# A change to a kernel

A Trainium2 kernel in raw Bass. Each change is traced through the code before it is run; then its result is given, and at the end why.

## The inputs

From the reference program:

~~~python
kernel_name = 'mk_seq_preln_d4_jaxref_r8_4e0b3b'
~~~

The reference program's inputs, by name, type and shape:

~~~text
L0_attn_x: float32 [16, 512, 128]
L0_attn_qkv_w: float32 [128, 384]
L0_attn_qkv_b: float32 [384]
L0_attn_out_w: float32 [128, 128]
L0_attn_out_b: float32 [128]
L0_attn_norm1_w: float32 [128]
L0_attn_norm2_w: float32 [128]
L0_attn_mlp_w1: float32 [128, 512]
L0_attn_mlp_b1: float32 [512]
L0_attn_mlp_w2: float32 [512, 128]
L0_attn_mlp_b2: float32 [128]
L0_ffn_W_r: float32 [128, 128]
L0_ffn_W_k: float32 [128, 128]
L0_ffn_W_v: float32 [128, 128]
L0_ffn_mu_r: float32 [128]
L0_ffn_mu_k: float32 [128]
L1_attn_Wq: float32 [128, 16, 64]
L1_attn_Wkv_down: float32 [128, 32]
L1_attn_Wk_up: float32 [32, 16, 64]
L1_attn_Wv_up: float32 [32, 16, 64]
L1_attn_Wout: float32 [16, 64, 128]
L1_ffn_router_w0: float32 [128, 32]
L1_ffn_wg0: float32 [32, 128, 64]
L1_ffn_wu0: float32 [32, 128, 64]
L1_ffn_wd0: float32 [32, 64, 128]
L1_ffn_router_w1: float32 [128, 32]
L1_ffn_wg1: float32 [32, 128, 64]
L1_ffn_wu1: float32 [32, 128, 64]
L1_ffn_wd1: float32 [32, 64, 128]
L2_attn_Wq: float32 [128, 128]
L2_attn_bq: float32 [128]
L2_attn_Wk: float32 [128, 128]
L2_attn_bk: float32 [128]
L2_attn_Wv: float32 [128, 128]
L2_attn_bv: float32 [128]
L2_attn_Wo: float32 [128, 128]
L2_attn_bo: float32 [128]
L2_ffn_router_w: float32 [8, 128]
L2_ffn_expert_weights: float32 [8, 128, 128]
L3_attn_norm_w: float32 [128]
L3_attn_in_proj_w: float32 [772, 128]
L3_attn_conv_w: float32 [512, 4]
L3_attn_conv_b: float32 [512]
L3_attn_dt_bias: float32 [4]
L3_attn_A_log: float32 [4]
L3_attn_D_param: float32 [4]
L3_attn_gate_w: float32 [256]
L3_attn_out_proj_w: float32 [128, 256]
L3_ffn_gamma1: float32 [128]
L3_ffn_Wq: float32 [128, 128]
L3_ffn_bq: float32 [128]
L3_ffn_Wdown: float32 [128, 64]
L3_ffn_bdown: float32 [64]
L3_ffn_Wup: float32 [64, 256]
L3_ffn_bup: float32 [256]
L3_ffn_Wo: float32 [128, 128]
L3_ffn_bo: float32 [128]
L3_ffn_gamma2: float32 [128]
L3_ffn_Wg: float32 [128, 8]
L3_ffn_bg: float32 [8]
L3_ffn_We: float32 [8, 128, 128]
~~~

## The kernel

This version passes the check below. Parts that the changes do not touch are left out, as marked.

~~~python
from contextlib import ExitStack
import numpy as np
import concourse.bass as bass
from concourse import mybir
ALU = mybir.AluOpType
ACT = mybir.ActivationFunctionType
AX = mybir.AxisListType.X
F32 = mybir.dt.float32
BF16 = mybir.dt.bfloat16
U32 = mybir.dt.uint32
I32 = mybir.dt.int32
SEQS, T, D = 16, 512, 128
TAPS = 4
PAD = TAPS - 1
P = 128
NT = T // P
PAIR = (0, 1)
H = 16
DH = D // H
HG = 4
LAT = 32
HD1 = 64
NE1, HID = 32, 64
NE2 = 8
DI, NH3, HP3 = 256, 4, 64
NEG = -1e30
LAYERS = 8
GROUPS, CHOICES = 2, 2
SLOTS_OF_SEQ = CHOICES * NT * GROUPS
BLOCK = 2 * P
BLOCKS = SEQS * T * CHOICES // BLOCK + NE1
REGION = BLOCK + SEQS * T
SPARE = CHOICES * NT * len(PAIR) * P
# ... lines 34 to 40 stand in the diff
        def sb(name, shape, dt=F32):
            return ctx.enter_context(nc.sbuf_tensor(name, shape, dt))
        def pair_sb(name, shape, dt=F32):
            return [sb(f"{name}{q}", shape, dt) for q in PAIR]
        resident = [name for name in dram if name not in SETUP_ONLY + EXPERTS_ONLY]
        W = {name: sb("w_" + name, list(dram[name].shape), dram[name].dtype)[:] for name in resident}
        absorbed_q = sb("absorbed_q", [P, HG, P])
        absorbed_o = sb("absorbed_o", [P, HG, P])
        neg_a = sb("neg_a", [P, NH3])
        one_minus_mu = sb("one_minus_mu", [P, 2])
        minus_half = sb("minus_half", [P, NT])
        taps_in = sb("taps_in", [P, TAPS, 4 * P])
        X = pair_sb("x", [P, NT, D])
        A = pair_sb("a", [P, NT, D])
        B = pair_sb("b", [P, NT, D])
        HR = pair_sb("hres", [P, NT, D])
        F = pair_sb("f", [P, PAD + T])
# ... lines 58 to 60 left out
        SSQ = pair_sb("ssq", [P, NT])
        RS = pair_sb("rs", [P, NT])
        VE = pair_sb("ve", [P, NT])
# ... lines 64 to 67 left out
        back = sb("back", [P, len(PAIR), 2 * SLOTS_OF_SEQ])
# ... lines 69 to 74 left out
        def cut(q, at, *shape):
            n = int(np.prod(shape))
            assert at + n <= 7168
            v = arena[q][:, at:at + n]
            names = " ".join("abc"[:len(shape)])
            kw = {k: s for k, s in zip("abc", shape)}
            return v.rearrange(f"p ({names}) -> p {names}", **kw) if len(shape) > 1 else v
        twin = [ctx.enter_context(nc.psum_tensor(f"twin{i}", [P, 2, 512], F32)) for i in range(4)]
        bank = [twin[i // 2][:, i % 2] for i in range(8)]
        def pb(q, b):
            return bank[4 * q + b]
        def pb3(q, b, n=4):
            return bank[4 * q + b].rearrange("p (t d) -> p t d", t=n)
# ... lines 88 to 198 left out
        mo_fb = [cut(q, 2656, 2, T) for q in PAIR]
# ... lines 200 to 202 left out
        ma_xd = [cut(q, 3584, NT, DI) for q in PAIR]
        ma_z = [cut(q, 4608, NT, DI) for q in PAIR]
# ... lines 205 to 215 stand in the diff
        ex_out = [cut(0, 4096 + T * i, T) for i in range(3)]
        ex_w = [cut(1, 4096 + T * i, 2, 2 * P) for i in range(3)]
# ... lines 218 to 222 left out
        ex_back = flat[:, 1280:1792].rearrange("p (s c) -> p s c", s=SEQS)
# ... lines 224 to 227 left out
        ex_delta = flat[:, 2832:2896].rearrange("p (g e) -> p g e", g=GROUPS)
        ex_found = flat[:, 2896:2912]
# ... lines 230 to 236 stand in the diff
            nc.vector.sem_clear(range(numbers[0], numbers[-1] + 1))
            nc.all_engine_barrier()
# ... lines 239 to 248 left out
        def fetch_rows(pool, sg, numbers):
            for m in numbers:
                q, n = divmod(m, SLOTS_OF_SEQ)
                pool.indirect_dma_start(got[q][:, n], None, sorted_y,
                                        bass.IndirectOffsetOnAxis(ap=back[:, q, n:n + 1].bitcast(U32), axis=0)
                                        ).then_inc(sg["m_got"], 16)
        for first, last in PARTS:
            if first == L1_EXPERTS + 1:
                sg = Signals()
                with nc.Block(no_gpsimd_drain=True) as block:
                    @block.sync
# ... lines 260 to 265 stand in the diff
                        sp.wait_ge(sg["e_starts_out"], 16)
                        sp.dma_start(start_row, starts.rearrange("p v -> (p v)").unsqueeze(0)
                                     ).then_inc(sg["e_start_row"], 16)
                        sp.wait_ge(sg["e_start_row"], 16)
                        sp.wait_ge(sg["m_sent"], 16 * 2 * SLOTS_OF_SEQ)
                        sp.wait_ge(setup["fronts_clear"], 16 * GROUPS)
                        of_block = [sp.alloc_register(f"start_of_block{i}") for i in range(4)]
                        for u in range(UNITS + STORE_LAG):
                            v = u - STORE_LAG
                            if v >= 0:
                                sp.wait_ge(sg["e_y"], v + 1)
# ... lines 277 to 279 left out
                            if u < UNITS:
                                sp.load(of_block, start_row[0:1, 4 * u:4 * (u + 1)])
                                if u >= AHEAD:
                                    sp.wait_ge(sg["e_turn"], u - AHEAD + 1)
# ... lines 284 to 288 left out
                                                 ).then_inc(sg[f"e_in{u % AHEAD}"], 16)
                        for i in range(3):
# ... lines 291 to 299 stand in the diff
                        pool.wait_ge(sg["m_sent"], 16 * 2 * SLOTS_OF_SEQ)
# ... lines 301 to 375 left out
                    def _(dve):
                        chain = [0]
                        def done(ins):
                            chain[0] += 1
                            ins.then_inc(sg["dve_order"], 1)
                            dve.wait_ge(sg["dve_order"], chain[0])
# ... lines 382 to 429 left out
                        for u in range(UNITS + 1):
# ... lines 431 to 437 left out
                            if u >= 1:
# ... lines 439 to 442 left out
                                dve.tensor_copy(ex_out[v % 3].rearrange("p (b c) -> p b c", b=2),
# ... lines 444 to 458 stand in the diff
                                sp.wait_ge(sg["m_x"], q + 1)
                                dst = kept_x[bass.ds(pair, 1), q].rearrange("b (t p) d -> p (b t) d", p=P)
                                sp.dma_start(dst, X[q][:]).then_inc(sg["m_kept"], 16)
                            for q in PAIR:
                                sp.wait_ge(sg["m_routed"], q + 1)
                                dst = routes[bass.ds(pair, 1), q].rearrange("b p c -> p (b c)")
                                sp.dma_start(dst, routed[:, q]).then_inc(sg["m_kept"], 16)
# ... lines 466 to 472 stand in the diff
                            for g in range(HG):
                                for s, rows4 in enumerate((at_k4, at_q4)):
                                    if (q, g, s) == (0, 0, 1):
                                        continue
                                    if g == 0:
                                        sp.wait_ge(sg["l2_roped"], 2 * q + s + 1)
                                    if (q, g, s) == (0, 1, 1):
                                        sp.wait_ge(sg["l2_roped"], 2)
                                    for j in range(HG):
# ... lines 482 to 492 stand in the diff
                        def mask(tag, c, u):
# ... lines 494 to 506 left out
                        def l1_masks():
# ... lines 508 to 510 left out
                            def split(c):
# ... lines 512 to 517 left out
                                pool.tensor_tensor(rest[0], value, parts[:, :, :, 0],
                                                   ALU.subtract).then_inc(sg["l1_part"], 1)
# ... lines 520 to 522 left out
                                pool.tensor_tensor(rest[1], rest[0], parts[:, :, :, 1],
                                                   ALU.subtract).then_inc(sg["l1_part"], 1)
                                pool.wait_ge(sg["l1_part"], 5 * c + 4)
                                pool.tensor_copy(parts[:, :, :, 2], rest[1]).then_inc(sg["l1_part"], 1)
                            for c in range(-2, QUARTETS + 1):
# ... lines 528 to 545 stand in the diff
                                        pool.tensor_scalar(VE[q][:], MV[q][:, :, 1], 1.0, kind[1], ALU.mult,
# ... lines 547 to 551 left out
                                    pool.tensor_tensor(RS[q][:], VE[q][:], minus_half[:],
                                                       ALU.pow).then_inc(sg["rstd_ready"], 1)
# ... lines 554 to 556 left out
                            if layer == L1_ATTENTION:
                                pool.wait_ge(sg["m_sent"], 16 * 2 * SLOTS_OF_SEQ)
# ... lines 559 to 566 stand in the diff
                    @block.vector
                    def _(dve):
# ... lines 569 to 571 left out
                        def done(ins):
                            chain[0] += 1
                            ins.then_inc(sg["dve_order"], 1)
                            dve.wait_ge(sg["dve_order"], chain[0])
                        def rstd():
                            norm[0] += 1
                            dve.wait_ge(sg["rstd_ready"], norm[0])
# ... lines 579 to 594 left out
                        def rms_stats(q, src, sq):
                            done(dve.tensor_tensor(sq, src, src, ALU.mult))
                            dve.tensor_reduce(SSQ[q][:], sq, AX, ALU.add).then_inc(sg["stats_ready"], 1)
                        def rms_apply(q, src, dst, ready):
                            rstd()
                            for t in range(NT):
                                i = dve.tensor_scalar(dst[:, t], src[:, t], RS[q][:, t:t + 1], None, ALU.mult)
                            i.then_inc(sg[ready], 1)
# ... lines 603 to 859 left out
                        def l2_attention():
                            for q in PAIR:
                                add_experts(q)
# ... lines 863 to 868 stand in the diff
                                    dve.scalar_tensor_tensor(at_kq[q][s], pb(q, s), W[bias], W["l2_rope_k"], ALU.add,
# ... lines 870 to 872 left out
                                va = at_va[q][:, :, 0:H * (DH + 1)].rearrange("p t (h c) -> p t h c", h=H)
                                dve.tensor_tensor(va[:, :, :, 0:DH], pb3(q, 2).rearrange("p t (h c) -> p t h c", h=H),
# ... lines 875 to 894 stand in the diff
                                layernorm_apply(q, "n_a")
                            def find(q):
                                lg = mo_lg[q][:, 0:NT, 0:NE2]
# ... lines 898 to 920 left out
                            def experts(q, numbers):
                                for e in numbers:
                                    gated_input(q, e, NE2 * q + e, "n", NE2 * q + e - 1)
# ... lines 924 to 940 left out
                        def l3_mamba():
# ... lines 942 to 1016 left out
                            for q in PAIR:
                                done(dve.tensor_tensor(ma_y[q], ma_y[q], ma_z[q], ALU.mult))
                                done(dve.tensor_tensor(ma_xd[q], ma_y[q], ma_y[q], ALU.mult))
                                dve.tensor_reduce(SSQ[q][:], ma_xd[q], AX, ALU.add).then_inc(sg["stats_ready"], 1)
                                done(dve.tensor_tensor(X[q][:], X[q][:], A[q][:], ALU.add))
                            for q in PAIR:
                                rms_apply(q, ma_y[q], ma_y[q], "l3_y")
                            for q in PAIR:
# ... lines 1025 to 1069 stand in the diff
                                dve.wait_ge(sg["f_gate_mm"], q + 1)
                                done(dve.tensor_tensor(lg, pb(q, 1)[:, 0:NT * NE2].rearrange("p (t e) -> p t e", t=NT),
                                                       W["l3f_bg"].unsqueeze(1).broadcast_to([P, NT, NE2]), ALU.add))
                                done(dve.tensor_reduce(red, lg, AX, ALU.max))
                                dve.tensor_tensor(lg, lg, red.unsqueeze(2).broadcast_to([P, NT, NE2]),
                                                  ALU.subtract).then_inc(sg["f_gate"], 1)
                            def gate_weights(q):
                                lg = mo_lg[q][:, 0:NT, 0:NE2]
                                red = mo_w[q][:, 0, 0:NT]
                                dve.wait_ge(sg["f_gexp"], q + 1)
                                done(dve.tensor_reduce(red, lg, AX, ALU.add))
                                done(dve.reciprocal(red, red))
# ... lines 1082 to 1118 stand in the diff
                        top = [0]
                        def to_f(q, wait, n, ready, scale=1.0, b=0):
                            act.wait_ge(sg[wait], n)
                            act.activation(F[q][:, PAD:], pb(q, b), ACT.Copy, scale=scale).then_inc(sg[ready], 1)
# ... lines 1123 to 1245 left out
                        def l2_attention():
# ... lines 1247 to 1255 left out
                            to_f(1, "l2_turn", 2, "l2_f", b=3)
                            act.wait_ge(sg["l2_roped"], 2)
                            for j in range(HG):
# ... lines 1259 to 1266 stand in the diff
                                           ACT.Copy).then_inc(sg[tag + "_ct"], 1)
                        def l2_moe():
# ... lines 1269 to 1273 left out
                        def l3_mamba():
# ... lines 1275 to 1282 left out
                            for q in PAIR:
# ... lines 1284 to 1295 left out
                                act.activation(sm[:, 9], sm[:, 6], ACT.Exp).then_inc(sg["l3_edec"], 1)
                            n = 0
                            for t in range(NT):
                                for q in PAIR:
# ... lines 1300 to 1302 left out
                                    act.activation(PR[q][:], pb(q, 0), ACT.Exp).then_inc(sg["l3_decay"], 1)
                                    n += 1
                            for q in PAIR:
                                for c in range(2):
# ... lines 1307 to 1331 stand in the diff
                        def turn(q, src, wait, n, ready, b=0):
# ... lines 1333 to 1336 left out
                        def tokens_by(q, b, w, width):
                            for t in range(NT):
                                i = pe.matmul(pb(q, b)[:, t * width:(t + 1) * width],
                                              F[q][:, PAD + t * P:PAD + (t + 1) * P], w, start=True, stop=True)
                            return i
# ... lines 1342 to 1711 left out
                        def l2_attention():
# ... lines 1713 to 1728 left out
                            for q in PAIR:
                                pe.wait_ge(sg["l2_y"], 2 * HG)
                                for t in range(NT):
                                    for j in range(HG):
                                        i = pe.matmul(pb3(q, 1)[:, t], at_y[q][j][:, t * P:(t + 1) * P],
# ... lines 1734 to 1739 stand in the diff
                                    pe.wait_ge(sg[tag + "_fb"], NE2 * q + e - 1)
# ... lines 1741 to 1743 left out
                            if e >= 1:
                                pe.wait_ge(sg[tag + "_fb"], NE2 * q + e)
# ... lines 1746 to 1767 left out
                        def l3_mamba():
# ... lines 1769 to 1852 left out
                            for q in PAIR:
                                pe.wait_ge(sg["l3_yt"], 2 * (q + 1))
                                for t in range(NT):
                                    for c in range(2):
# ... lines 1857 to 1863 stand in the diff
                                pe.wait_ge(sg["f_f"], q + 1)
                                pe.matmul(pb(q, 0)[0:64], W["l3f_wd"], F[q][:, PAD:], start=True,
                                          stop=True).then_inc(sg["f_down_mm"], 1)
                                tokens_by(q, 1, W["l3f_wq"], D).then_inc(sg["f_q_mm"], 1)
                                pe.wait_ge(sg["f_dt"], q + 1)
                                for t in range(NT):
                                    o = pb3(q, 2 + t // 2, 2)[:, t % 2]
                                    pe.matmul(o, ht_dt[q][0:64, t * P:(t + 1) * P], W["l3f_wup"], start=True, stop=False,
# ... lines 1872 to 1905 stand in the diff
TILES_OF = ((3,), (2,), (1, 0))
# ... lines 1907 to 1947 left out
    first = NE1 * REGION + P * (n // GROUPS)[None, :] + i[:, None]
# ... lines 1949 to 1954 left out
def kernel(**inputs):
# ... lines 1956 to 2023 left out
    dram = {k: nc.dram_tensor(k, v.shape, mybir.dt.from_np(v.dtype), kind="ExternalInput").ap() for k, v in a.items()}
    x = np.ascontiguousarray(g["L0_attn_x"]).reshape(SEQS // 2, 2, T, D)
    x_in = nc.dram_tensor("x_in", x.shape, F32, kind="ExternalInput").ap()
# ... lines 2027 to 2035 stand in the diff
    return run(nc, [a], core_ids=[0]).results[0]["x_out"].reshape(SEQS, T, D)
~~~

## The check

Each version is built for the chip and then run in the instruction-level simulator with its race detector on. The run must end, and the outputs must be finite and agree with the reference within bounds. A version can fail by a data race, a semaphore race, a deadlock, NaN or inf, wrong values, a read of memory that it has not written, or a refusal by the build. The simulator fills memory that was never written with NaN and refuses most reads of bytes that still belong to an earlier tile. The race detector takes semaphore waits and drains, with what follows from them, as order. Queue order serves between TensorE's matmuls and transposes, except in the row-tile case below; on another engine it does not order a compute instruction's write after an earlier compute instruction's read, whatever the distance. It also counts as data races, when nothing orders them, two engines on one PSUM bank and 32-partition quadrant, reads included; two matmuls from different row tiles of one tiling mode into one bank and quadrant; and two Pool instructions in which different Q7 cores both read or both write the same 16 partitions, the cores being counted from each operand's start partition. A wait on an engine's compute instruction covers its earlier compute instructions. Most reads of SBUF or PSUM bytes last written under another tensor's name are refused, padding included.

## Change 1, to the kernel above

~~~diff
--- before.py
+++ after.py
@@ -34,7 +34,7 @@
 UNITS = BLOCKS
 AHEAD = 6
 STORE_LAG = 9
-PARTS = ((0, 4), (4, 8))
+PARTS = ((0, 4), (4, 8), (8, 9))
 L1_ATTENTION, L1_EXPERTS, L2_ATTENTION = 2, 3, 4
 def program(nc, dram, x_in, out, sorted_x, sorted_y, kept_x, routes, returns, starts):
     with ExitStack() as ctx:
@@ -205,11 +205,18 @@
         ma_y = [cut(q, 5632, NT, DI) for q in PAIR]
         ma_sm = [cut(q, 6656, 16, 16) for q in PAIR]
         ma_tmp = [cut(q, 6912, DI) for q in PAIR]
-        ht_q = [cut(q, 0, NT, D) for q in PAIR]
-        ht_pr = [cut(q, 512, 2048) for q in PAIR]
-        ht_sc = [cut(q, 2560, NT, H, H) for q in PAIR]
-        ht_o = [cut(q, 3584, NT, D) for q in PAIR]
-        ht_sm = [cut(q, 4096, 2, NT * H) for q in PAIR]
+        spent = W["mo_wgu"]
+        ht_q = [W["l0_wo4"], absorbed_q[:]]
+        ht_o = ht_q
+        ht_kv = [W["l0_cs_feat"].rearrange("p s (u c) -> p (s u) c", u=2),
+                 spent[:, 7168:8192].rearrange("p (t c) -> p t c", t=NT)]
+        ht_sc = [spent[:, 1024 * q:1024 * (q + 1)].rearrange("p (t h g) -> p t h g", t=NT, h=H) for q in PAIR]
+        ht_pr = [spent[:, 2048 * (i + 1):2048 * (i + 2)] for i in range(2)]
+        ht_sm = [spent[:, 6144 + 128 * q:6272 + 128 * q].rearrange("p (s c) -> p s c", s=2) for q in PAIR]
+        ht_norm = [spent[:, 6400 + 12 * q:6412 + 12 * q].rearrange("p (s t) -> p s t", s=3) for q in PAIR]
+        ht_f = [absorbed_o[:].rearrange("p g d -> p (g d)"), spent[:, 6424:6936]]
+        ht_x = [W["l0_w1"].rearrange("p (t d) -> p t d", t=NT), W["l0_w2"]]
+        ht_res = [W["l0_wk4"], W["l0_wq4"]]
         ht_dt = [cut(q, 4224, T) for q in PAIR]
         ex_in = [t[q][:].rearrange("p t d -> p (t d)") for t in (A, B, HR) for q in PAIR]
         ex_wd = [cut(g, 0, NE1 * P) for g in range(GROUPS)]
@@ -230,7 +237,7 @@
         ident, ident_b = W["ident"], W["ident_b"]
         LN = ("ln", 1e-5)
         norms_of_layer = [[LN, ("rms", 1e-6, D), ("rms", 1e-6, D)], [LN], [LN], [LN], [LN], [LN],
-                          [LN, ("rms", 1e-5, D), ("rms", 1e-5, DI)], [LN, ("rms", 1e-6, D), ("rms", 1e-6, D)]]
+                          [LN, ("rms", 1e-5, D), ("rms", 1e-5, DI)], [LN, ("rms", 1e-6, D)]]
         def clear_signals():
             numbers = sorted(s.num for s in pool_of_signals)
             assert numbers == list(range(numbers[0], numbers[-1] + 1)), numbers
@@ -260,6 +267,7 @@
                     def _(sp):
                         for g in range(GROUPS):
                             sp.dma_start(ex_wd[g], dram["mo_wd2"][:, g]).then_inc(sg["e_wd"], 16)
+                        sp.dma_start(kept_x[SEQS // 2], kept_x[0]).then_inc(sg["e_first_x"], 16)
                         sp.dma_start(ex_routes, routes.rearrange("b q p c -> p (b q) c")).then_inc(sg["e_routes"], 16)
                         sp.wait_ge(sg["e_starts"], 1)
                         sp.dma_start(starts, ex_start_i[0:BLOCKS]).then_inc(sg["e_starts_out"], 16)
@@ -291,9 +299,11 @@
                             sp.wait_ge(sg[f"e_stored{i}"], 16 * (UNITS // 3))
                         sp.dma_start(returns[0:SEQS // 2].rearrange("b p c -> p b c"),
                                      ex_back.rearrange("p (b q) c -> p b (q c)", q=2)).then_inc(sg["e_returns"], 16)
-                        sp.dma_start(returns[SEQS // 2], ex_back[:, 0:2].rearrange("p q c -> p (q c)")
-                                     ).then_inc(sg["e_returns"], 16)
-                        sp.wait_ge(sg["e_returns"], 32)
+                        for n in range(2):
+                            sp.dma_start(returns[SEQS // 2 + n], ex_back[:, 2 * n:2 * (n + 1)].rearrange("p q c -> p (q c)")
+                                         ).then_inc(sg["e_returns"], 16)
+                        sp.wait_ge(sg["e_returns"], 48)
+                        sp.wait_ge(sg["e_first_x"], 16)
                     @block.gpsimd
                     def _(pool):
                         send_rows(pool, sg)
@@ -444,15 +454,16 @@
                                                 twin[2 + v % 2][:, :, 0:2 * D]).then_inc(sg["e_y"], 1)
                             if u % 5 == 4 and u // 5 < SEQS:
                                 find_returns(u // 5)
-                        dve.tensor_copy(back[:], ex_back[:, 0:2]).then_inc(sg["e_first_back"], 1)
+                        dve.tensor_copy(back[:], ex_back[:, 2:4]).then_inc(sg["e_first_back"], 1)
                 clear_signals()
-            with nc.Fori(0, SEQS // 2) as pair:
+            with nc.Fori(0, SEQS // 2 if first < LAYERS else 1) as pair:
                 sg = Signals()
                 with nc.Block(no_gpsimd_drain=True) as block:
                     @block.sync
                     def _(sp):
-                        for q in PAIR:
-                            src = (x_in if first == 0 else kept_x)[bass.ds(pair, 1), q].rearrange("b (t p) d -> p (b t) d", p=P)
+                        for q in PAIR if first < LAYERS else ():
+                            src = (x_in[bass.ds(pair, 1), q] if first == 0 else kept_x[bass.ds(pair + 1, 1), q]
+                                   ).rearrange("b (t p) d -> p (b t) d", p=P)
                             sp.dma_start(X[q][:], src).then_inc(sg[f"x_loaded{q}"], 16)
                         if first <= L1_EXPERTS < last:
                             for q in PAIR:
@@ -466,7 +477,7 @@
                             sp.wait_ge(sg["m_kept"], 16 * 2 * len(PAIR))
                         if first == L1_EXPERTS + 1:
                             sp.wait_ge(sg["m_added"], len(PAIR))
-                            sp.dma_start(back[:].rearrange("p q c -> p (q c)"), returns[bass.ds(pair + 1, 1)].rearrange(
+                            sp.dma_start(back[:].rearrange("p q c -> p (q c)"), returns[bass.ds(pair + 2, 1)].rearrange(
                                 "b p c -> p (b c)")).then_inc(sg["m_back"], 16)
                         for q in PAIR if first <= L2_ATTENTION < last else ():
                             sp.wait_ge(sg[f"l2_rows_clear{q}"], 2)
@@ -482,11 +493,11 @@
                                         h = HG * g + j
                                         sp.dma_start(rows4[q][LAT * j:LAT * j + DH, g], at_kq[q][s][DH * h:DH * (h + 1)]
                                                      ).then_inc(sg[f"l2_rows{q}{g}"], 16)
-                        for q in PAIR if last == LAYERS else ():
+                        for q in PAIR if last >= LAYERS else ():
                             dst = out[bass.ds(pair, 1), q].rearrange("b (t p) d -> p (b t) d", p=P)
                             sp.wait_ge(sg["layers_done"], q + 1)
-                            sp.dma_start(dst, X[q][:]).then_inc(sg["x_stored"], 16)
-                        if last == LAYERS:
+                            sp.dma_start(dst, ht_x[q]).then_inc(sg["x_stored"], 16)
+                        if last >= LAYERS:
                             sp.wait_ge(sg["x_stored"], 32)
                     @block.gpsimd
                     def _(pool):
@@ -528,18 +539,57 @@
                                 split(c + 1)
                                 for u in range(STEPS_OF):
                                     mask("l1", c, u)
-                        def l2_masks():
+                        def product(m):
+                            phase, q, t = m // (2 * NT), m // NT % 2, m % NT
+                            if m >= 2:
+                                pool.wait_ge(sg["f_read"], m - 1)
+                            kv = ht_kv[q][:, t]
+                            if phase == 0:
+                                pr = ht_pr[m % 2].rearrange("p (h g d) -> p h g d", h=H, g=H)
+                                left = ht_q[q][:, t].rearrange("p (h d) -> p h d", h=H).unsqueeze(2)
+                                right = kv[:, 0:D].rearrange("p (g d) -> p g d", g=H).unsqueeze(1)
+                                shape = [P, H, H, DH]
+                            else:
+                                pool.wait_ge(sg["f_exp"], q + 1)
+                                pr = ht_pr[m % 2].rearrange("p (h d g) -> p h d g", h=H, d=DH)
+                                left = ht_sc[q][:, t].unsqueeze(2)
+                                right = kv[:, D:2 * D].rearrange("p (g d) -> p d g", g=H).unsqueeze(1)
+                                shape = [P, H, DH, H]
+                            pool.tensor_tensor(pr, left.broadcast_to(shape), right.broadcast_to(shape),
+                                               ALU.mult).then_inc(sg["f_pool"], 1)
+                        def finish_norms():
+                            for q in PAIR:
+                                ssq, ve, rs = (ht_norm[q][:, i] for i in range(3))
+                                pool.wait_ge(sg["f_ssq"], q + 1)
+                                pool.tensor_scalar(ve, ssq, 1.0 / D, 1e-6, ALU.mult, ALU.add).then_inc(sg["f_ve"], 1)
+                                pool.wait_ge(sg["f_ve"], q + 1)
+                                pool.tensor_tensor(rs, ve, minus_half[:], ALU.pow).then_inc(sg["f_rs"], 1)
+                        def l2_clear():
                             for q in PAIR:
                                 pool.memset(at_va[q], 1.0).then_inc(sg["l2_ones"], 1)
                                 pool.memset(at_shift[q], 0.0).then_inc(sg["l2_pads"], 1)
-                            pool.wait_ge(sg["m_back"], 16)
+                        def l2_masks():
                             for c in range(QUARTETS):
                                 for u in range(STEPS_OF):
                                     mask("l2", c, u)
-                                fetch_rows(pool, sg, range(HG * c, HG * (c + 1)))
+                                    if u == 1 and c < HEAD_QUARTETS:
+                                        product(4 + 2 * c)
+                                if c < HEAD_QUARTETS:
+                                    product(5 + 2 * c)
+                        if first == L2_ATTENTION:
+                            l2_clear()
+                            product(0)
+                            product(1)
+                        if first == LAYERS:
+                            for m in range(4 * NT):
+                                product(m)
+                            finish_norms()
                         n = 0
-                        for layer in range(first, last):
+                        for layer in range(first, min(last, LAYERS)):
                             for of_layer, kind in enumerate(norms_of_layer[layer]):
+                                if (layer, of_layer) == (LAYERS - 2, 2):
+                                    pool.wait_ge(sg["m_back"], 16)
+                                    fetch_rows(pool, sg, range(2 * SLOTS_OF_SEQ))
                                 for q in PAIR:
                                     pool.wait_ge(sg["stats_ready"], n + 1)
                                     if kind[0] == "ln":
@@ -559,8 +609,11 @@
                                 forget(pool, sg["m_sent"])
                                 l1_masks()
                             if layer == L2_ATTENTION:
-                                pool.wait_ge(sg["rstd_ready"], n)
+                                product(2)
+                                product(3)
                                 l2_masks()
+                            if layer == L2_ATTENTION + 1:
+                                finish_norms()
                         if first <= L2_ATTENTION < last:
                             pool.wait_ge(sg["m_got"], 16 * 2 * SLOTS_OF_SEQ)
                             forget(pool, sg["m_got"])
@@ -863,6 +916,9 @@
                                 layernorm_stats(q)
                             for q in PAIR:
                                 layernorm_apply(q, "l2_a")
+                            for m in range(2):
+                                take(m, 0)
+                                take(m, 1)
                             for q in PAIR:
                                 for s, bias in enumerate(("l2_bk", "l2_bq")):
                                     dve.wait_ge(sg["l2_qk_mm"], 2 * q + s + 1)
@@ -875,20 +931,37 @@
                                                   W["l2_bv"].rearrange("p (h c) -> p h c", h=H).unsqueeze(1).broadcast_to(
                                                       [P, NT, H, DH]), ALU.add).then_inc(sg["l2_v"], 1)
                             dve.wait_ge(sg["l2_pads"], 2)
+                            take(2, 0)
+                            take(2, 1)
                             def beside(c, u):
-                                pass
+                                if (c, u) in TAKE_STEP:
+                                    take(*TAKE_STEP[c, u])
+                                if (c, u) == (-1, 1):
+                                    head_maxima(0)
+                                if (c, u) == (0, 2):
+                                    head_sums(0)
+                                if (c, u) == (3, 1):
+                                    head_maxima(1)
+                                if (c, u) == (4, 1):
+                                    head_sums(1)
+                                if (c, u) == (5, 1):
+                                    head_outputs(0)
+                                if (c, u) == (7, 1):
+                                    head_outputs(1)
                             twin_attention("l2", beside)
                             for q in PAIR:
                                 done(dve.tensor_tensor(X[q][:], X[q][:],
                                                        W["l2_bo"].unsqueeze(1).broadcast_to([P, NT, D]), ALU.add))
                                 dve.wait_ge(sg["l2_out_mm"], q + 1)
-                                done(dve.tensor_tensor(X[q][:], X[q][:], pb3(q, 1), ALU.add))
+                                dve.tensor_tensor(X[q][:], X[q][:], pb3(q, 1), ALU.add).then_inc(sg["l2_added"], 1)
+                                dve.wait_ge(sg["l2_added"], q + 1)
                                 layernorm_stats(q)
+                            finish()
                         def gated_input(q, e, k, tag, used):
                             dve.wait_ge(sg[tag + "_weights"], k + 1)
                             if e >= 2:
                                 dve.wait_ge(sg[tag + "_up"], used)
-                            dve.tensor_tensor(mo_fb[q][:, e % 2], F[q][:, PAD:], pb(q, 1 + e % 2),
+                            dve.tensor_tensor(mo_fb[q][:, e % 2], ht_f[q] if tag == "f" else F[q][:, PAD:], pb(q, 1 + e % 2),
                                               ALU.mult).then_inc(sg[tag + "_fb"], 1)
                         def l2_moe():
                             for q in PAIR:
@@ -1025,45 +1098,61 @@
                                 dve.wait_ge(sg["l3_out_mm"], q + 1)
                                 done(dve.tensor_tensor(X[q][:], X[q][:], pb3(q, 2), ALU.add))
                                 layernorm_stats(q)
-                        def l3_ffn():
+                        def l3_front():
                             for q in PAIR:
                                 layernorm_apply(q, None)
                                 rms_stats(q, A[q][:], B[q][:])
                             for q in PAIR:
                                 rms_apply(q, A[q], B[q], "f_b")
-                                done(dve.tensor_tensor(HR[q][:], A[q][:],
+                                done(dve.tensor_tensor(ht_res[q], A[q][:],
                                                        W["l3f_bo"].unsqueeze(1).broadcast_to([P, NT, D]), ALU.add))
                             for q in PAIR:
                                 dve.wait_ge(sg["f_q_mm"], q + 1)
-                                done(dve.tensor_tensor(ht_q[q], pb3(q, 1),
-                                                       W["l3f_bq"].unsqueeze(1).broadcast_to([P, NT, D]), ALU.add))
-                                for t in range(NT):
-                                    dve.wait_ge(sg["f_kv_mm"], NT * q + 2 * (t // 2) + 2)
-                                    pr = ht_pr[q].rearrange("p (h g d) -> p h g d", h=H, g=H)
-                                    qb = ht_q[q][:, t].rearrange("p (h d) -> p h d", h=H).unsqueeze(2)
-                                    kb = pb3(q, 2 + t // 2, 2)[:, t % 2, 0:D].rearrange("p (g d) -> p g d", g=H).unsqueeze(1)
-                                    done(dve.tensor_tensor(pr, qb.broadcast_to([P, H, H, DH]), kb.broadcast_to([P, H, H, DH]),
-                                                           ALU.mult))
-                                    done(dve.tensor_reduce(ht_sc[q][:, t], pr, AX, ALU.add))
-                                sc = ht_sc[q].rearrange("p t h g -> p (t h) g")
-                                red = ht_sm[q][:, 0]
-                                done(dve.tensor_reduce(red, sc, AX, ALU.max))
-                                dve.tensor_tensor(sc, sc, red.unsqueeze(2).broadcast_to([P, NT * H, H]),
-                                                  ALU.subtract).then_inc(sg["f_sc"], 1)
-                            def weigh_values(q, t):
-                                pr = ht_pr[q].rearrange("p (h d g) -> p h d g", h=H, d=DH)
-                                ab = ht_sc[q][:, t].unsqueeze(2)
-                                vb = pb3(q, 2 + t // 2, 2)[:, t % 2, D:2 * D].rearrange("p (g d) -> p d g", g=H).unsqueeze(1)
-                                done(dve.tensor_tensor(pr, ab.broadcast_to([P, H, DH, H]), vb.broadcast_to([P, H, DH, H]),
-                                                       ALU.mult))
-                                done(dve.tensor_reduce(ht_o[q][:, t].rearrange("p (h d) -> p h d", h=H), pr, AX, ALU.add))
+                                dve.tensor_tensor(ht_q[q], pb3(q, 1), W["l3f_bq"].unsqueeze(1).broadcast_to([P, NT, D]),
+                                                  ALU.add).then_inc(sg["f_q"], 1)
+                        def take(m, half):
+                            phase, q, t = m // (2 * NT), m // NT % 2, m % NT
+                            dve.wait_ge(sg["f_pool"], m + 1)
+                            heads = slice(H // 2 * half, H // 2 * (half + 1))
+                            if phase == 0:
+                                i = dve.tensor_reduce(ht_sc[q][:, t, heads], ht_pr[m % 2].rearrange(
+                                    "p (h g d) -> p h g d", h=H, g=H)[:, heads], AX, ALU.add)
+                            else:
+                                i = dve.tensor_reduce(ht_o[q][:, t].rearrange("p (h d) -> p h d", h=H)[:, heads],
+                                                      ht_pr[m % 2].rearrange("p (h d g) -> p h d g", h=H, d=DH)[:, heads],
+                                                      AX, ALU.add)
+                            if half == 1:
+                                i.then_inc(sg["f_read"], 1)
+                        def head_maxima(q):
+                            sc = ht_sc[q].rearrange("p t h g -> p (t h) g")
+                            red = ht_sm[q][:, 0]
+                            dve.wait_ge(sg["f_read"], NT * (q + 1))
+                            done(dve.tensor_reduce(red, sc, AX, ALU.max))
+                            dve.tensor_tensor(sc, sc, red.unsqueeze(2).broadcast_to([P, NT * H, H]),
+                                              ALU.subtract).then_inc(sg["f_sc"], 1)
+                        def head_sums(q):
+                            red = ht_sm[q][:, 1]
+                            dve.wait_ge(sg["f_exp"], q + 1)
+                            done(dve.tensor_reduce(red, ht_sc[q].rearrange("p t h g -> p (t h) g"), AX, ALU.add))
+                            done(dve.reciprocal(red, red))
+                        def head_outputs(q):
+                            o = ht_o[q].rearrange("p t (h d) -> p (t h) d", h=H)
+                            dve.wait_ge(sg["f_read"], 2 * NT + NT * (q + 1))
+                            dve.tensor_tensor(o, o, ht_sm[q][:, 1].unsqueeze(2).broadcast_to([P, NT * H, DH]),
+                                              ALU.mult).then_inc(sg["f_o"], 1)
+                        def finish():
                             def residual(q):
                                 dve.wait_ge(sg["f_out_mm"], q + 1)
-                                done(dve.tensor_tensor(HR[q][:], HR[q][:], pb3(q, 1), ALU.add))
-                                rms_stats(q, HR[q][:], B[q][:])
-                                done(dve.tensor_tensor(X[q][:], X[q][:], HR[q][:], ALU.add))
+                                done(dve.tensor_tensor(ht_res[q], ht_res[q], pb3(q, 1), ALU.add))
+                                done(dve.tensor_tensor(B[q][:], ht_res[q], ht_res[q], ALU.mult))
+                                dve.tensor_reduce(ht_norm[q][:, 0], B[q][:], AX, ALU.add).then_inc(sg["f_ssq"], 1)
+                                done(dve.tensor_tensor(ht_x[q], ht_x[q], ht_res[q], ALU.add))
                             def second_norm(q):
-                                rms_apply(q, HR[q], B[q], "f_b2")
+                                dve.wait_ge(sg["f_rs"], q + 1)
+                                for t in range(NT):
+                                    i = dve.tensor_scalar(B[q][:, t], ht_res[q][:, t], ht_norm[q][:, 2, t:t + 1], None,
+                                                          ALU.mult)
+                                i.then_inc(sg["f_b2"], 1)
                             def gate(q):
                                 lg = mo_lg[q][:, 0:NT, 0:NE2]
                                 red = mo_w[q][:, 0, 0:NT]
@@ -1082,37 +1171,39 @@
                                 done(dve.tensor_tensor(lg, lg, red.unsqueeze(2).broadcast_to([P, NT, NE2]), ALU.mult))
                                 thirds(lg, mo_c3[q][:, 0:NT * 12].bitcast(BF16).rearrange("p (g s e) -> p g s e", s=3, e=NE2),
                                        "f_c3")
-                            for q in PAIR:
-                                sc = ht_sc[q].rearrange("p t h g -> p (t h) g")
-                                red = ht_sm[q][:, 1]
-                                dve.wait_ge(sg["f_exp"], q + 1)
-                                done(dve.tensor_reduce(red, sc, AX, ALU.add))
-                                done(dve.reciprocal(red, red))
-                                for t in range(NT):
-                                    weigh_values(q, t)
-                                    if q == 1:
-                                        (residual, second_norm, gate, gate_weights)[t](0)
-                                o = ht_o[q].rearrange("p t (h d) -> p (t h) d", h=H)
-                                dve.tensor_tensor(o, o, red.unsqueeze(2).broadcast_to([P, NT * H, DH]),
-                                                  ALU.mult).then_inc(sg["f_o"], 1)
                             def experts(q, numbers):
                                 for e in numbers:
                                     gated_input(q, e, NE2 * q + e, "f", NE2 * q + e - 1)
+                            residual(0)
                             residual(1)
+                            second_norm(0)
+                            second_norm(1)
+                            gate(0)
+                            gate(1)
+                            gate_weights(0)
                             experts(0, (0, 1))
-                            second_norm(1)
-                            experts(0, (2,))
-                            gate(1)
-                            experts(0, (3, 4))
                             gate_weights(1)
-                            experts(0, (5, 6, 7))
+                            experts(0, range(2, NE2))
                             for q in PAIR:
                                 if q == 1:
                                     experts(1, range(NE2))
                                 dve.wait_ge(sg["f_up"], NE2 * (q + 1))
-                                dve.tensor_tensor(X[q][:], X[q][:], pb3(q, 3), ALU.add).then_inc(sg["layers_done"], 1)
+                                dve.tensor_tensor(ht_x[q], ht_x[q], pb3(q, 3), ALU.add).then_inc(sg["layers_done"], 1)
+                        def finish_alone():
+                            for m in range(2 * NT):
+                                take(m, 0)
+                                take(m, 1)
+                            for q in PAIR:
+                                head_maxima(q)
+                            for q in PAIR:
+                                head_sums(q)
+                                for m in range(2 * NT + NT * q, 3 * NT + NT * q):
+                                    take(m, 0)
+                                    take(m, 1)
+                                head_outputs(q)
+                            finish()
                         for layer in (l0_attention, l0_channel_mix, l1_attention, l1_route, l2_attention, l2_moe,
-                                      l3_mamba, l3_ffn)[first:last]:
+                                      l3_mamba, l3_front, finish_alone)[first:last]:
                             layer()
                     @block.scalar
                     def _(act):
@@ -1259,8 +1350,12 @@
                                 act.dma_start(at_q4[0][LAT * j:LAT * j + DH, 0], at_kq[0][1][DH * j:DH * (j + 1)]
                                               ).then_inc(sg["l2_rows00"], 16)
                             def beside(c, u):
-                                pass
+                                if (c, u) == (0, 0):
+                                    head_exponents(0)
+                                if (c, u) == (4, 0):
+                                    head_exponents(1)
                             twin_attention("l2", beside)
+                            finish()
                         def small_ct(q, tag):
                             act.wait_ge(sg[tag + "_ct_mm"], q + 1)
                             act.activation(mo_ct[q].bitcast(BF16)[0:24, 0:T], pb(q, 2).bitcast(BF16)[0:24, 0:T],
@@ -1307,25 +1402,43 @@
                                     act.wait_ge(sg["l3_yt_mm"], 2 * q + c + 1)
                                     act.activation(ma_xc[q][:, c], pb(q, c), ACT.Copy,
                                                    scale=W["l3_gw"][:, c:c + 1]).then_inc(sg["l3_yt"], 1)
-                        def l3_ffn():
+                        def l3_front():
                             for q in PAIR:
                                 to_f(q, "f_turn", q + 1, "f_f", W["l3f_g1"][:, 0:1])
+                            act.wait_ge(sg["x_stored"], 32)
+                            for q in PAIR:
+                                act.activation(ht_x[q], X[q][:], ACT.Copy).then_inc(sg["f_x"], 1)
                             for q in PAIR:
                                 act.wait_ge(sg["f_down_mm"], q + 1)
                                 act.activation(ht_dt[q][0:64], pb(q, 0)[0:64], ACT.Identity,
                                                bias=W["l3f_bd"][0:64, 0:1]).then_inc(sg["f_dt"], 1)
                             for q in PAIR:
-                                act.wait_ge(sg["f_sc"], q + 1)
-                                act.activation(ht_sc[q], ht_sc[q], ACT.Exp, scale=DH ** -0.5).then_inc(sg["f_exp"], 1)
-                            for q in PAIR:
-                                to_f(q, "f_turn2", q + 1, "f_f2")
-                                to_f(q, "f_turn3", q + 1, "f_f3", W["l3f_g2"][:, 0:1])
+                                for half in range(2):
+                                    act.wait_ge(sg["f_kv_mm"], NT * q + 2 * (half + 1))
+                                    act.activation(ht_kv[q][:, 2 * half:2 * (half + 1)], pb3(q, 2 + half, 2),
+                                                   ACT.Copy).then_inc(sg["f_kv"], 1)
+                        def head_exponents(q):
+                            act.wait_ge(sg["f_sc"], q + 1)
+                            act.activation(ht_sc[q], ht_sc[q], ACT.Exp, scale=DH ** -0.5).then_inc(sg["f_exp"], 1)
+                        def finish():
+                            for q in PAIR:
+                                act.wait_ge(sg["f_turn2"], q + 1)
+                                act.activation(ht_f[q], pb(q, 0), ACT.Copy).then_inc(sg["f_f2"], 1)
+                            for q in PAIR:
+                                act.wait_ge(sg["f_turn3"], q + 1)
+                                act.activation(ht_f[q], pb(q, 0), ACT.Copy, scale=W["l3f_g2"][:, 0:1]).then_inc(sg["f_f3"], 1)
+                            for q in PAIR:
                                 act.wait_ge(sg["f_gate"], q + 1)
                                 act.activation(mo_lg[q][:, 0:NT, 0:NE2], mo_lg[q][:, 0:NT, 0:NE2],
                                                ACT.Exp).then_inc(sg["f_gexp"], 1)
+                            for q in PAIR:
                                 small_ct(q, "f")
+                        def finish_alone():
+                            for q in PAIR:
+                                head_exponents(q)
+                            finish()
                         for layer in (l0_attention, l0_channel_mix, l1_attention, l1_route, l2_attention, l2_moe,
-                                      l3_mamba, l3_ffn)[first:last]:
+                                      l3_mamba, l3_front, finish_alone)[first:last]:
                             layer()
                     @block.tensor
                     def _(pe):
@@ -1734,6 +1847,7 @@
                                                       W["l2_wo4"][:, j], start=(j == 0), stop=(j == HG - 1),
                                                       skip_group_check=True)
                                 i.then_inc(sg["l2_out_mm"], 1)
+                            finish(True)
                         def expert_step(q, e, tag, weights):
                             if e < NE2:
                                 if e >= 2:
@@ -1857,7 +1971,7 @@
                                         i = pe.matmul(pb3(q, 2)[:, t], ma_xc[q][:, c, t * P:(t + 1) * P], W["l3_wout"][:, c],
                                                       start=(c == 0), stop=(c == 1), skip_group_check=True)
                                 i.then_inc(sg["l3_out_mm"], 1)
-                        def l3_ffn():
+                        def l3_front():
                             for q in PAIR:
                                 turn(q, B[q], "f_b", q + 1, "f_turn")
                             for q in PAIR:
@@ -1872,34 +1986,46 @@
                                               skip_group_check=True)
                                     pe.matmul(o, W["ones"][0:1, :], W["l3f_bup"], start=False, stop=True,
                                               skip_group_check=True).then_inc(sg["f_kv_mm"], 1)
-                            def output(q):
+                        def finish(behind_attention=False):
+                            def by_f(q, b, w, width):
+                                for t in range(NT):
+                                    i = pe.matmul(pb(q, b)[:, t * width:(t + 1) * width], ht_f[q][:, t * P:(t + 1) * P], w,
+                                                  start=True, stop=True)
+                                return i
+                            for q in PAIR:
                                 turn(q, ht_o[q], "f_o", q + 1, "f_turn2")
+                            for q in PAIR:
                                 pe.wait_ge(sg["f_f2"], q + 1)
-                                tokens_by(q, 1, W["l3f_wo"], D).then_inc(sg["f_out_mm"], 1)
-                            def gate(q):
+                                if behind_attention:
+                                    pe.wait_ge(sg["l2_added"], q + 1)
+                                by_f(q, 1, W["l3f_wo"], D).then_inc(sg["f_out_mm"], 1)
+                            for q in PAIR:
                                 turn(q, B[q], "f_b2", q + 1, "f_turn3")
+                            for q in PAIR:
                                 pe.wait_ge(sg["f_f3"], q + 1)
-                                tokens_by(q, 1, W["l3f_wg"], NE2).then_inc(sg["f_gate_mm"], 1)
+                                by_f(q, 1, W["l3f_wg"], NE2).then_inc(sg["f_gate_mm"], 1)
                             def experts(q, steps):
                                 for e in steps:
                                     expert_step(q, e, "f", W["l3f_we"])
-                            output(0)
-                            gate(0)
                             small_turn(0, "f")
-                            output(1)
                             pe.wait_ge(sg["f_ct"], 1)
-                            experts(0, (0, 1, 2))
-                            gate(1)
-                            experts(0, (3, 4, 5))
+                            experts(0, (0, 1))
                             small_turn(1, "f")
-                            experts(0, (6, 7, 8))
+                            experts(0, range(2, NE2 + 1))
                             pe.wait_ge(sg["f_ct"], 2)
                             experts(1, range(NE2 + 1))
+                        def finish_alone():
+                            finish()
                         for layer in (l0_attention, l0_channel_mix, l1_attention, l1_route, l2_attention, l2_moe,
-                                      l3_mamba, l3_ffn)[first:last]:
+                                      l3_mamba, l3_front, finish_alone)[first:last]:
                             layer()
                 clear_signals()
 QUARTETS = len(PAIR) * HG
+HEAD_QUARTETS = 6
+TAKE_STEP = {(-2, 1): (3, 0), (-2, 3): (3, 1)}
+for c_ in range(HEAD_QUARTETS):
+    TAKE_STEP[c_ + 1, 0], TAKE_STEP[c_ + 1, 2] = (4 + 2 * c_, 0), (4 + 2 * c_, 1)
+    TAKE_STEP[c_ + 1, 4], TAKE_STEP[c_ + 1, 5] = (5 + 2 * c_, 0), (5 + 2 * c_, 1)
 STATE_BANK = ((4, 5, 4), (6, 7, 5))
 ROWS_BANK = ((1, 5), (6, 7))
 STEPS_OF = 6
@@ -2027,9 +2153,9 @@
     out = nc.dram_tensor("x_out", x.shape, F32, kind="ExternalOutput").ap()
     sorted_x = [nc.dram_tensor(f"sorted_x{i}", (NE1 * REGION + SPARE, D), F32).ap() for i in range(GROUPS)]
     sorted_y = nc.dram_tensor("sorted_y", (GROUPS * BLOCKS * BLOCK, D), F32).ap()
-    kept_x = nc.dram_tensor("kept_x", x.shape, F32).ap()
+    kept_x = nc.dram_tensor("kept_x", (SEQS // 2 + 1, len(PAIR), T, D), F32).ap()
     routes = nc.dram_tensor("routes", (SEQS // 2, len(PAIR), P, 3 * SLOTS_OF_SEQ), F32).ap()
-    returns = nc.dram_tensor("returns", (SEQS // 2 + 1, P, len(PAIR) * 2 * SLOTS_OF_SEQ), F32).ap()
+    returns = nc.dram_tensor("returns", (SEQS // 2 + 2, P, len(PAIR) * 2 * SLOTS_OF_SEQ), F32).ap()
     starts = nc.dram_tensor("starts", (BLOCKS, 2 * GROUPS), I32).ap()
     program(nc, dram, x_in, out, sorted_x, sorted_y, kept_x, routes, returns, starts)
     a["x_in"] = x
~~~

### Trace

**Step 1. The diff, hunk by hunk.**
- `PARTS` gains `(8, 9)`.
- The `ht_*` views move from the arena into spent weights: `l0_wo4`, `absorbed_q`, `l0_cs_feat`, `mo_wgu`, `absorbed_o`, `l0_w1`, `l0_w2`, `l0_wk4`, `l0_wq4`. Only `ht_dt` stays in the arena.
- Layer 7 loses its third norm.
- The experts block copies `kept_x[0]` to `kept_x[8]`, stores `returns[8]` and `returns[9]`, and seeds `back` from sequences 2 and 3.
- The loop over part (4, 8) loads `kept_x[pair + 1]` and `returns[pair + 2]`, and stores `ht_x` to `out[pair]`.
- Pool gets `product`, `finish_norms` and an early `l2_clear`, and `fetch_rows` moves to norm (6, 2). The `rstd_ready` wait before `l2_masks` goes.
- DVE gets `take`, `head_*`, `finish` and `finish_alone`; Act and PE are split likewise.
- `TAKE_STEP`, `kept_x` and `returns` take new entries and sizes.

**Step 2. Which pair is finished where?** Trip p loads `kept_x[p+1]` and ends in `l3_front`. Trip p+1 finishes it and stores to `out[p+1]`. Trip 7 loads `kept_x[8]`, a copy of pair 0. The extra part finishes it with pair = 0 into `out[0]`, replacing what trip 0 stored there. `x_stored` 32 and the block ends order the two stores. The copy is issued after the loop that waited `m_kept` 64, and is closed by `e_first_x` 16.

**Step 3. `returns`.** Trip 0 handles pair 1, with `back` from `ex_back[:, 2:4]`. Trip p loads `returns[p+2]` for the next trip's pair p+2. Trip 6 loads index 8 (pair 0), and trip 7 loads index 9, in bounds of 10. Three stores make 48, as waited.

**Step 4. Does trip 0's finish read unwritten or non-finite bytes?** It reads weights under the same tensor names, written before. Scores are shifted by their maximum, so exponents are at most 1 and sums at least 1. `ve` has 1e-6 added. `ht_norm` is written before it is read. The junk stays finite. The loads of those resident weights are left out.

**Step 5. Overlap inside `spent`.** sc takes 0–2048, pr 2048–4096 and 4096–6144, sm 6144–6400, norm 6400–6424, f 6424–6936, kv 7168–8192. They are disjoint. The products are 16·16·8 = 2048 elements and the scores 4·16·16 = 1024. The declared shapes of `mo_wgu` and `l0_cs_feat` are left out. All Pool operands lie in SBUF, so the rule against GpSimd on PSUM holds; K and V are first copied out by Act (`f_kv`).

**Step 6. The product/take ring.** `product(m)` waits `f_read` m−1, so takes 0..m−2 have read slot m%2. `take(m, ·)` waits `f_pool` m+1. The `f_read` increment sits on half 1 and covers half 0.
- First: products 0 and 1 run at block start, takes 0 and 1 before the q/k adds. Products 2 and 3 follow Pool's layer-4 norm; take 2 follows, take 3 is at (-2,1) and (-2,3).
- Middle: product 8 sits at Pool (2,1), waiting `f_read` 7 (take 6 at DVE (2,0),(2,2)) and `f_exp` 1. Take 8 comes at (3,0).
- Last: product 15 comes after c = 5, take 15 at (6,4),(6,5).

**Step 7. Head steps.** `head_maxima(0)` at (-1,1) needs `f_read` 4, and takes 0–3 are issued. Act's (0,0) exponent needs `f_sc` 1. `head_maxima(1)` at (3,1) needs 8, and take 7 was at (2,4),(2,5). `head_outputs(0)` at (5,1) needs 12, and take 11 was at (4,5). `head_outputs(1)` at (7,1) needs 16. `take(8)` overwrites `ht_q[0]` through `ht_o`; all phase-0 products of q = 0 are complete by `f_pool`.

**Step 8. Can Pool block the attention?** Product 6 at Pool (1,1) waits for DVE (1,2). Product 12 at (4,1) waits for Act (4,0), which waits for DVE (3,1). A cycle needs, for example, DVE at (1,0..2), or Act before (4,0), to need a mask behind Pool's stall. The bodies of `mask` and `twin_attention` are left out. The takes trail their products by about a quartet. This remains the least certain place.

**Step 9. The removed `rstd_ready` wait.** VE is next written for layer 5, after `stats_ready`. DVE sends that after `rstd()` waited for the pow that read VE. The chain orders write after read. Pool issues layer-5 norms, then `finish_norms`. DVE sends both stats before `finish`, so `second_norm`'s wait on `f_rs` is met.

**Step 10. The early `l2_clear`.** It writes arena regions at block start. The earlier trip is behind a barrier. DVE's first arena write in the block might come from `add_experts`, which is left out. The old wait counted only Pool's own norms, though it followed DVE statistics indirectly.

**Step 11. PSUM in `finish`.** `turn` writes banks 0 and 4 after `l2_y` 8 and `f_o`. `by_f` writes banks 1 and 5 after `l2_added`, by which DVE has read the attention output. The gate's matmul in the same bank waits `f_f3`, which follows `f_b2` and DVE's residual read. Expert banks follow `f_c3` and `f_ct`. PE steps 0 and 1 match DVE's `experts(0, (0, 1))`; then `gate_weights(1)` feeds `small_turn(1)`. Act computed both exponents before `small_ct(0)`, and DVE issued `gate(1)` first. No cycle.

**Step 12. B reuse.** The reduce that reads B is followed by a `done` before `second_norm` overwrites it. The next write of B, by `rms_stats` in `l3_mamba`, comes after the experts, hence after PE's reads.

**Step 13. `ht_x`.** Act overwrites it only after `x_stored` 32, and X is final by `f_turn`. X is loaded again only in the next trip.

**Step 14. Gather and part (8, 9).** `fetch_rows` waits `m_back`, which follows `m_added`; all 32 gathers are waited at the end. In the last part products 0–15 pair with `finish_alone`'s takes; product 8 waits `f_exp` 1, given after `head_maxima(0)`. Norm counts match: layer 7 needs two kinds, and `f_ssq` replaces the third.

**Step 15. Forecast.** No printed line gives a fault. The remaining risks are the Pool stalls of step 8 (deadlock) and the early memset of step 10 (race). The riskiest new access is Act's overwrite of `ht_x`, closed by `act.wait_ge(sg["x_stored"], 32)`. A pass is expected.

Verdict before the run: it passes the check (chance of passing: 77 in 100).

### Result

The version passed the check. It also gave the right result on a Trainium2 chip.

## Why change 1 passed

A near version failed with a data race:

~~~text
RaceCondition: Single-core race (core 0)
WRITE(w_l0_w1) without proper synchronization with prior op READ(w_l0_w1) that updates signal16 to 16, but this WRITE only waited on signal16 >= 0 since its last clear or decrement (544 increments before that are not counted). The prior op is SDMA packets on HWDGE queue of SP (qSPDynamicHW) engines 0,1,2,3,4,5,6,7,8,9,10,11,12,13,14,15 (#486 on engine 0).
[cut]
~~~

From that version to this one:

~~~diff
--- before.py
+++ after.py
@@ -1406,4 +1406,5 @@
                             for q in PAIR:
                                 to_f(q, "f_turn", q + 1, "f_f", W["l3f_g1"][:, 0:1])
+                            act.wait_ge(sg["x_stored"], 32)
                             for q in PAIR:
                                 act.activation(ht_x[q], X[q][:], ACT.Copy).then_inc(sg["f_x"], 1)
~~~

The place most easily broken is the reuse of `ht_x`. In part (4, 8) SP stores it with `sp.dma_start(dst, ht_x[q]).then_inc(sg["x_stored"], 16)`, and in the same trip Act refills it in `l3_front` with `act.activation(ht_x[q], X[q][:], ACT.Copy)` for the next trip. `ht_x[0]` is `W["l0_w1"]`, the tensor in the message.

The line that keeps it right is `act.wait_ge(sg["x_stored"], 32)`: two stores of 16 each, so 32 is reached only when both have finished reading. The near version lacks exactly this line. Its message names a WRITE of `w_l0_w1` against a READ by SDMA packets on SP's queue that takes `signal16` to 16, while the write waited on >= 0. That fits the first store against Act's copy. The message prints no name for `signal16`, but the store is the only printed DMA on SP's queue that reads `ht_x[0]`, it increments `x_stored`, and the added wait on `x_stored` alone removes the fault.

SP's own `sp.wait_ge(sg["x_stored"], 32)` holds back only SP, and `layers_done` shows that the sum is ready, not that the store has read it. The deciding rule, from the DMA page, is that the data has landed only at the full semaphore increment, 16 per DMA; the message applies it to the read.

The trace in hindsight. The forecast was right. Steps 13 and 15 decided it, naming `ht_x` and the wait for 32. Recounted: ring slots m%2 with waits of m − 1, `f_read` 4, 8, 12 and 16, `m_kept` 64, `e_returns` 48, and `returns` up to index 9 of 10. Step 8 (the bodies of `mask` and `twin_attention`), step 10 (`add_experts`) and the declared shapes in step 5 rested on left-out lines. The pass settles the doubts of steps 8 and 10 for the simulator: no deadlock, no race on the early memsets. The chip run gave the right result as well.

To carry over. When a result is moved to a buffer that a DMA stores while another engine refills it in the same loop trip, check that the refilling engine waits, itself or through a signal from an engine that has waited, for the full count of all those stores, here 32 for two.
